# A change to a kernel

A Trainium2 kernel in raw Bass. Each change is traced through the code before it is run; then its result is given, and at the end why.

## The inputs

From the reference program:

~~~python
kernel_name = 'mk_adj_resnorm_d4_adj_256_a24c0c'
~~~

The reference program's inputs, by name, type and shape:

~~~text
x: float32 [4096, 256]
adj: int32 [4096, 4096]
L0_gnn_W: float32 [4, 256, 64]
L0_gnn_a: float32 [4, 128, 1]
L1_gnn_W: float32 [256, 256]
L1_gnn_a1: float32 [64]
L1_gnn_a2: float32 [64]
L2_gnn_W: float32 [256, 256]
L2_gnn_a_src: float32 [256, 1]
L2_gnn_a_dst: float32 [256, 1]
L2_gnn_W_bcdt: float32 [256, 384]
L2_gnn_b_bcdt: float32 [384]
L2_gnn_abp_w: float32 [128, 256]
L2_gnn_abp_b: float32 [256]
L2_gnn_cp_w: float32 [128, 1]
L2_gnn_cp_b: float32 [1]
L2_gnn_W_hz: float32 [256, 1024]
L2_gnn_b_hz: float32 [1024]
L2_gnn_out_w: float32 [512, 256]
L2_gnn_out_b: float32 [256]
L2_gnn_fe1_w: float32 [256, 512]
L2_gnn_fe1_b: float32 [512]
L2_gnn_fe_ln_g: float32 [512]
L2_gnn_fe_ln_b: float32 [512]
L2_gnn_fe2_w: float32 [512, 256]
L2_gnn_fe2_b: float32 [256]
L2_gnn_A: float32 [128]
L2_gnn_D: float32 [1]
L2_gnn_g1_w: float32 [512, 512]
L2_gnn_g1_b: float32 [512]
L2_gnn_g_ln_g: float32 [512]
L2_gnn_g_ln_b: float32 [512]
L2_gnn_g2_w: float32 [512, 256]
L2_gnn_g2_b: float32 [256]
L2_gnn_ln_g: float32 [256]
L2_gnn_ln_b: float32 [256]
L3_gnn_W: float32 [256, 256]
L3_gnn_b: float32 [256]
L3_gnn_a: float32 [256, 1]
~~~

## The kernel

This version passes the check below. Parts that the changes do not touch are left out, as marked.

~~~python
from contextlib import ExitStack
import concourse.bass as bass
from concourse import mybir
ds = bass.ds
ALU = mybir.AluOpType
ACT = mybir.ActivationFunctionType
AX = mybir.AxisListType
RMAX = bass.bass_isa.ReduceOp.max
F32 = mybir.dt.float32
BF16 = mybir.dt.bfloat16
FP8 = mybir.dt.float8e4
U8 = mybir.dt.uint8
# ... lines 13 to 16 left out
F = 256
T = N // P
QT = 4
QUADS = T // QT
H = 4
# ... lines 22 to 27 left out
NG = N // GI
# ... lines 29 to 38 left out
PACKED_FIRST = QUADS
# ... lines 40 to 45 left out
CREDIT = 2
# ... lines 47 to 74 left out
    def settle(self):
        self.start += self.local
        self.base, self.local = self.start, 0
    def leave(self, trips):
        assert self.local == self.per, (self.local, self.per)
        self.start += trips * self.per
        self.base, self.local = self.start, 0
    def next(self):
        self.local += 1
        return self.base + self.local
def gnn_kernel(nc, A, out, last_layer=3):
    with ExitStack() as ctx:
        def sb(name, shape, dt=F32):
            return ctx.enter_context(nc.sbuf_tensor(name, shape, dt))
        def sem(name):
            return ctx.enter_context(nc.semaphore(name))
        packed = sb("packed", [P, Q, N // 4], U32)
        x = sb("x", [P, T, F])
        hv = sb("hv", [P, T, F + 1])
        h = hv[:, :, 0:F]
        values = sb("values", [P, 2, T, 2 * KW], BF16)
        above = sb("above", [P, 2, Q, GI], FP8)
        rings = sb("rings", [P, CHUNK * 2 * C + 2 * (2 * Q * WORDS)], U32)
        ring = rings[:, CHUNK * 2 * C:].rearrange("p (o s q w) -> p o s q w", o=2, s=2, q=Q)
        edge = rings[:, 0:2 * Q * WORDS].rearrange("p (s q w) -> p s q w", s=2, q=Q)
        pos = ring[:, 0]
        neg = ring[:, 1]
        srow = sb("srow", [P, 2, GI])
        arena = sb("arena", [P, T * F])
        weights = sb("weights", [P, 2, F + 2 * H])
        avec = sb("avec", [P, 2, F])
        bvec = sb("bvec", [P, F])
        scores = sb("scores", [P, 2 * H, T])
        kscores = sb("kscores", [P, H, T])
        kpass = sb("kpass", [P, 2, T])
        emul = sb("emul", [P, 2, H, T])
        cmul = sb("cmul", [P, 2, H, T])
        zrow = sb("zrow", [P, 3, H, T])
        smax = sb("smax", [P, 2, H])
        srcT = sb("srcT", [P, P])
        sums = sb("sums", [P, 2, GT, 2, C])
        quot = sb("quot", [P, 3, GT, C])
        vtmp_pool = sb("vtmp_pool", [P, 2, CHUNK, C])
        vtmp_dve = rings[:, 0:CHUNK * 2 * C].bitcast(F32).rearrange("p (a n c) -> p a n c", a=2, c=C)
        prod = neg[:, :].rearrange("p s q w -> p (s q w)").bitcast(F32)[:, 0:2 * F].rearrange("p (s f) -> p s f", s=2)
        lnst2 = sb("lnst", [P, 2, QT, 16])
        lnst = lnst2[:, 0]
        exponents = sb("exponents", [P, 1 + GT])
        minus_half, minus_one = exponents[:, 0:1], exponents[:, 1:1 + GT].unsqueeze(2)
        credits = sb("credits", [P, 16])
        ident = sb("ident", [P, P])
        powers = sb("powers", [P, BITS, P], BF16)
        adj_in = arena[:, 0:4096].bitcast(I32).rearrange("p (s n) -> p s n", s=2)
        adj_bf = arena[:, 4096:6144].bitcast(BF16).rearrange("p (s n) -> p s n", s=2)
# ... lines 129 to 136 stand in the diff
                self.view, self.at = view, 0
            def take(self, *shape):
                n = 1
                for d in shape:
                    n *= d
                piece = self.view[:, self.at:self.at + n]
                self.at += n
                assert self.at <= self.view.shape[1]
                names = "abc"[:len(shape)]
                if len(shape) == 1:
                    return piece
                return piece.rearrange(f"p ({' '.join(names)}) -> p {' '.join(names)}", **dict(zip(names, shape)))
        room = Room(arena[:, :])
        m_fe1, m_fe2 = room.take(2, DI), room.take(4, F)
        m_bdtc, m_abp = room.take(2, 2 * SD + 1), room.take(F)
        m_hz, m_out = room.take(2, 2 * DI), room.take(4, F)
        m_g1 = room.take(4, DI)
        room = Room(vroom[:, 0:T * KW])
        m_g2 = room.take(4, F)
        row = {name: room.take(w) for name, w in (("fe1_b", DI), ("g1_b", DI), ("out_b", F), ("fe2_b", F),
                                                  ("g2_b", F), ("ln_g", F))}
        x4 = room.take(4 * EI)
        wide_e, hs2 = room.take(ET, DI), room.take(2, ET, F)
        uT = x4.rearrange("p (b n) -> p b n", b=4)
        bdt = x4[:, 0:ET * 2 * SD].rearrange("p (t c) -> p t c", t=ET)
        dt_exp = x4[:, ET * 2 * SD:ET * 3 * SD].rearrange("p (t c) -> p t c", t=ET)
        w_c, row_A, row_bc, row_cp = (x4[:, i * SD:(i + n) * SD] for i, n in ((0, 2), (2, 1), (3, 1), (4, 1)))
        w_c = w_c.rearrange("p (k c) -> p k c", k=2)
        room = Room(vroom[:, T * KW:])
        w2 = room.take(DEPTH, GI)
        henh, diff, base = room.take(2, ET, F), room.take(ET, F), room.take(ET, F)
        gate, z_tanh = room.take(ET, F), room.take(2, EI)
        rroom = rings[:, :].bitcast(F32)
        attn = rroom[:, 2 * Q * WORDS:2 * Q * WORDS + 2 * GT * VW].rearrange("p (o t f) -> p o t f", o=2, t=GT)
        wide_g = Room(sums[:, :, :, :, :].rearrange("p a t k c -> p (a t k c)")).take(ET, DI)
        wide_tanh = Room(vtmp_pool[:, :, :, :].rearrange("p a n c -> p (a n c)")).take(4, EI)
        wideT = Room(above[:, :, :, :].rearrange("p s q n -> p (s q n)").bitcast(F32)).take(4, EI)
        room = Room(quot[:, :, :, :].rearrange("p a t c -> p (a t c)"))
        hsT, baT = room.take(2, EI), room.take(EI)
        whT = powers[:, :, :].bitcast(F32).rearrange("p k n -> p (k n)").rearrange("p (k n) -> p k n", k=2)
        z_part = avec[:, :, :]
# ... lines 178 to 206 left out
        s_w = sem("weights_loaded")
# ... lines 208 to 213 left out
        s_dve = sem("dve_chain")
        s_pool = sem("pool_chain")
        s_elulow = sem("elu_low")
        s_eluadd = sem("elu_added")
        s_eluexp = sem("elu_exp")
# ... lines 219 to 243 left out
        s_quot = sem("quotients_made")
# ... lines 245 to 271 left out
        def _(sp):
# ... lines 273 to 331 left out
            def e_matrices():
                sp.wait_ge(s_packed, T * 2 + CREDIT)
# ... lines 334 to 340 left out
            def e_rows():
                sp.wait_ge(s_unit, (H + H - 1) * UNITS + CREDIT)
# ... lines 343 to 365 left out
            for l in range(4):
# ... lines 367 to 370 left out
                if l < min(3, last_layer):
# ... lines 372 to 381 left out
                if l == last_layer:
                    break
            with sp.Fori(0, QUADS) as q:
                sp.wait_ge(s_xmade, q * QT + (T * NORMS[4] + QT))
                sp.dma_start(out[ds(q * (QT * P), QT * P), :].rearrange("(t p) f -> p t f", p=P),
                             x[:, ds(q * QT, QT), :]).then_inc(s_out, 16)
            sp.wait_ge(s_out, 16 * QUADS)
# ... lines 389 to 410 left out
        def chunk_of(c):
            return (vtmp_dve, vtmp_pool)[c % 2], c // FIRST_CHUNKS, c % FIRST_CHUNKS * CHUNK
# ... lines 413 to 415 left out
        def _(pool):
            chain = Chain(s_pool)
            pool.memset(exponents[:, 1:1 + GT], -1.0)
            for i, signal in enumerate((s_quot, s_quot)):
# ... lines 420 to 431 left out
            def make_rstd(l, q, st=lnst):
                pool.wait_ge(s_var, q + (NORMS[l] * QUADS + 1))
                pool.nop(nofuse=True)
                pool.tensor_scalar(st[:, :, 8:9], st[:, :, 7:8], EPS, None, ALU.add).then_inc(s_pool, 1)
                pool.wait_ge(s_pool, chain.next())
                pool.tensor_tensor(st[:, :, 9:10], st[:, :, 8:9],
                                   minus_half.unsqueeze(2).to_broadcast([P, QT, 1]), ALU.pow)\
                    .then_inc(s_rstd, 1)
            def rstd_of_quads(l):
                for q in range(QUADS):
# ... lines 442 to 447 left out
            def quotient(l, p, g, par):
# ... lines 449 to 451 left out
                if l < 3:
# ... lines 453 to 459 left out
                    pool.tensor_tensor(quot[:, 2], quot[:, 0], quot[:, 1], ALU.add).then_inc(s_pool, 1)
# ... lines 461 to 479 left out
                done.then_inc(s_quot, 1)
            def attention(l):
# ... lines 482 to 484 left out
                for p in range(H if l < 3 else H - 1):
                    links = per_group - (0 if p < H - 1 else VALUE_LINKS * kinds)
                    if p < H - 1:
                        pool.wait_ge(s_unit, p * UNITS + (CREDIT + TURN[l] * H * UNITS))
# ... lines 489 to 496 left out
                    def next_values(g):
                        for kind in range(kinds):
                            made = value_parts(pool, chain, vtmp_pool, kind, g * GT, GT, p + 1, 1 - p % 2)
# ... lines 500 to 525 left out
                make_rstd(4, QUADS - 1)
                chain.settle()
            def rstd(stats, waits, at, signal):
                pool.wait_ge(waits, at)
                pool.nop(nofuse=True)
                pool.tensor_scalar(stats[:, 8:9], stats[:, 7:8], EPS, None, ALU.add).then_inc(s_pool, 1)
# ... lines 532 to 534 left out
            def dense2():
# ... lines 536 to 540 left out
                def finish(j):
                    tile = o_diff[j // (EG - 1)]
                    for t in range(ET):
# ... lines 544 to 546 left out
                        pool.tensor_tensor(tile[:, t, :], tile[:, t, :], row["ln_b"], ALU.add).then_inc(s_pool, 1)
                        xt = x[:, j * ET + t, :]
                        pool.wait_ge(s_pool, chain.next())
                        pool.tensor_tensor(xt, xt, tile[:, t, :], ALU.add).then_inc(E.x, 1)
                def parts(j):
# ... lines 552 to 556 left out
                    pool.tensor_tensor(o_base[b], henh[:, j % 2], hs2[:, j % 2], ALU.add).then_inc(E.parts, 1)
                def fuse(j):
                    b = j // (EG - 1)
                    pool.wait_ge(E.gate, j + 1)
                    pool.tensor_scalar(o_gate[b], o_gate[b], 0.5, 0.5, ALU.mult, ALU.add).then_inc(s_pool, 1)
# ... lines 562 to 565 left out
                    pool.tensor_tensor(o_diff[b], o_diff[b], o_base[b], ALU.add).then_inc(E.fused, 1)
# ... lines 567 to 578 left out
                    if 2 <= i:
                        fuse(i - 2)
                rstds(2, EG - 3, E.f_var, E.f_rstd)
                finish(EG - 3)
                pool.wait_ge(E.x, (EG - 2) * ET)
                parts(EG - 2)
                rstds(3, EG - 3, E.l_var, E.l_rstd)
                rstds(1, EG - 2, E.g_var, E.g_rstd)
                parts(EG - 1)
                rstds(1, EG - 1, E.g_var, E.g_rstd)
                fuse(EG - 2)
                rstds(2, EG - 2, E.f_var, E.f_rstd)
                finish(EG - 2)
                fuse(EG - 1)
                rstds(3, EG - 2, E.l_var, E.l_rstd)
                rstds(2, EG - 1, E.f_var, E.f_rstd)
                finish(EG - 1)
                rstds(3, EG - 1, E.l_var, E.l_rstd)
                chain.settle()
            for l in range(last_layer + 1):
                if l == 3:
                    dense2()
                if 0 < l < 3:
                    rstd_of_quads(l)
                global_max(l)
                if l != 2:
                    attention(l)
            if last_layer == 2:
                dense2()
            if last_layer < 3:
                rstd_of_quads(last_layer + 1)
        @block.scalar
        def _(act):
            def copy_quad_xT(l, q):
                for half in range(2):
                    act.wait_ge(s_xtps, q * 2 + (l * 2 * QUADS + half + 2))
                    act.activation(xT[:, 2 * half:2 * half + 2].rearrange("p t k n -> p (t k n)"), bank[half][:, :],
                                   ACT.Copy).then_inc(s_xt, 1)
            def copy_quad_h(l, q):
                for i in range(QT):
                    act.wait_ge(s_hps, q * QT + (l * T + i + 1))
# ... lines 620 to 630 stand in the diff
                    act.activation(srcT[:, :], bank[4][:, 0:P], ACT.Copy).then_inc(s_src, 1)
                act.wait_ge(s_shift, l + 1)
                e, c = (m[:, :, :, :].rearrange("p k h t -> p k (h t)") for m in (emul, cmul))
                if l == 2:
                    act.activation(b_col, emul[:, 0, 0, :], ACT.Exp)
                    act.activation(emul[:, 1, 0, :], emul[:, 0, 0, :], ACT.Exp, scale=SLOPES[2]).then_inc(s_exps, 1)
                elif l < 3:
                    act.activation(e[:, 1], e[:, 0], ACT.Exp, scale=SLOPES[l])
                    act.activation(e[:, 0], e[:, 0], ACT.Exp)
                    act.activation(c, c, ACT.Exp).then_inc(s_exps, 1)
                else:
                    act.activation(emul[:, 0, 0, :], emul[:, 0, 0, :], ACT.Exp).then_inc(s_exps, 1)
            def first_casts(l):
                before = first_values_until(l) - first_chunks(l)
                for pair in range(0, first_chunks(l), 2):
                    for c in (pair, pair + 1):
                        vtmp, kind, j0 = chunk_of(c)
                        act.wait_ge(s_vbig, before + c + 1)
                        act.activation(first_part(kind, j0, 0), vtmp[:, 0], ACT.Copy).then_inc(s_vcast, 1)
                    for c in (pair, pair + 1):
                        vtmp, kind, j0 = chunk_of(c)
                        act.wait_ge(s_vrest, before + c + 1)
                        act.activation(first_part(kind, j0, 1), vtmp[:, 1], ACT.Copy).then_inc(s_vcast, 1)
            def attention(l):
                with act.Fori(0, H // 2) as pp:
                    for slot in range(2):
                        p = pp * 2 + slot
                        act.activation(kpass[:, slot:slot + 1, :], kscores[:, ds(p, 1), :], ACT.Copy)\
                            .then_inc(s_kpass, 1)
                        act.wait_ge(s_kpass, p + (l * H + 1))
                        act.nop(nofuse=True)
                        with act.Fori(0, NG // 2) as gg:
                            for par in range(2):
                                act.wait_ge(s_srow[par], (p * (NG // 2) + gg + (l * H * NG // 2 + 1)) * 16)
                                act.nop(nofuse=True)
                                for k in range(BITS):
                                    act.wait_ge(s_sides, (p * NG + gg * 2) * BITS
                                                + (l * H * UNITS + par * BITS + k - 1 + CREDIT))
                                    act.nop(nofuse=True)
                                    for q in range(Q):
                                        last = act.activation(
                                            above[:, k % 2, q, :], srow[:, par, :], ACT.Relu, scale=BIG,
                                            bias=kpass[:, slot, q * BITS + k:q * BITS + k + 1], saturate=False)
                                    last.then_inc(s_above, 1)
            def row_exp(g):
                act.wait_ge(E.shifted, g + 1)
                act.activation(srow[:, g % 2, :], srow[:, g % 2, :], ACT.Exp, scale=B2 / 2).then_inc(E.rowexp, 1)
            def relu(m):
# ... lines 679 to 685 left out
                act.activation(w2[:, m % DEPTH, :], srow[:, g % 2, :], ACT.Relu, scale=b_col[:, jt:jt + 1],
# ... lines 687 to 699 left out
            def dense2():
                act.wait_ge(E.ready, 1)
                def gates(i, b):
# ... lines 703 to 708 left out
                    act.activation(z_tanh[:, b % 2, :], ps[:, EI:2 * EI], ACT.Tanh, scale=0.5,
                                   bias=c_hz_half[:, b:b + 1]).then_inc(E.z, 1)
                def linear(half, ps, gain, shift, lin, tanh, made):
                    for b in (2 * half, 2 * half + 1):
                        src = ps[:, (b % 2) * EI:(b % 2 + 1) * EI]
                        act.activation(lin[:, b, :], src, ACT.Identity, scale=gain[:, b:b + 1],
                                       bias=shift[:, b:b + 1])
                        last = act.activation(tanh[:, b, :], src, ACT.Tanh, scale=gain[:, b:b + 1],
                                              bias=shift[:, b:b + 1])
                    last.then_inc(made, 1)
                def scale_rows(g):
                    act.wait_ge(E.inv, g + 1)
                    for it in range(GT):
                        tile = attn[:, g % 2, it, 0:F]
                        last = act.activation(tile, tile, ACT.Copy, scale=inv2[:, g % 2, it:it + 1])
# ... lines 724 to 735 left out
                def gate_tanh(j):
                    tile = o_gate[j // (EG - 1)]
                    act.wait_ge(E.gate_in, j + 1)
                    act.activation(tile, tile, ACT.Tanh, scale=0.5).then_inc(E.gate, 1)
# ... lines 740 to 755 left out
                for i in range(EG):
                    old, j, g = 2 <= i, i - 2, i // 2
                    for slot in range(SLOTS):
# ... lines 759 to 768 left out
                        if slot == 4:
                            for t in range(ET):
                                act.wait_ge(E.top, i * ET + t + 1)
                                act.activation(dt_exp[:, t, :], bdt[:, t, SD:2 * SD], ACT.Exp,
# ... lines 773 to 791 left out
                            if i % 2 == 1:
                                copy_bank(g, 1)
                            if old:
                                act.wait_ge(E.g_silu, (j + 1) * 2)
                            elif i > 0:
                                act.wait_ge(E.e_silu, i * 2)
                            for half, ps in ((0, ps_b), (1, ps_a)):
                                act.wait_ge(E.n8, i * 2 + half + 1)
                                linear(half, ps, fe_gain, fe_shift, wideT, wide_tanh, E.e_lin)
                        if slot == 15:
                            if i % 2 == 1:
                                copy_bank(g, 2)
                            for b in (2, 3):
                                gates(i, b)
                copy_bank(NG - 1, GT - 1)
                scale_rows(NG - 1)
                copy_xT(0)
                copy_xT(1)
                comb(EG - 2)
                comb(EG - 1)
                copy_h(0)
                tanh3(0)
                act.wait_ge(E.e_silu, EG * 2)
                g_linear(EG - 2)
                copy_h(1)
                copy_xT(2)
                copy_xT(3)
                tanh3(1)
                gate_tanh(EG - 2)
                g_linear(EG - 1)
                for r in (2, 3):
                    copy_h(r)
                    tanh3(r)
                    copy_xT(r + 2)
                gate_tanh(EG - 1)
                for r in range(4, EG):
                    copy_h(r)
                    if r + 2 < EG:
                        copy_xT(r + 2)
                    tanh3(r)
            for l in range(last_layer + 1):
# ... lines 833 to 846 stand in the diff
                    first_casts(l)
                if l < 2:
                    attention(l)
# ... lines 850 to 856 stand in the diff
        def _(pe):
            def dense(l, q):
                for half in range(2):
                    for i in (2 * half, 2 * half + 1):
                        if l > 0:
                            pe.wait_ge(s_xmade, q * QT + (NORMS[l] * T + i + 1))
                        for k in range(2):
                            last = pe.transpose(bank[half][:, (i % 2 * 2 + k) * P:(i % 2 * 2 + k + 1) * P],
                                                x[:, q * QT + i, k * P:(k + 1) * P], ident[:, :])
                    last.then_inc(s_xtps, 1)
                pe.wait_ge(s_h, q * QT + (l * T + 1))
                width = F + 2 * H
                for i in range(QT):
                    pe.wait_ge(s_xt, q * 2 + (l * 2 * QUADS + i // 2 + 1))
                    for k in range(2):
                        last = pe.matmul(bank[2 + i][:, 0:width], xT[:, i, k, :], weights[:, k, 0:width],
                                         start=(k == 0), stop=(k == 1))
                    last.then_inc(s_hps, 1)
            def pack(t):
                for half in range(2):
                    pe.wait_ge(s_adjbf, t * 2 + half + 1)
                    pe.wait_ge(s_packed, t * 2 + (half + 1))
                    pe.nop(nofuse=True)
                    for q in range(2):
                        for k in range(BITS):
                            j = q * BITS + k
                            last = pe.matmul(bank[6 + half][:, q * P:(q + 1) * P],
                                             adj_bf[:, half, j * P:(j + 1) * P], powers[:, k, :],
                                             start=(k == 0), stop=(k == BITS - 1))
                    last.then_inc(s_packmm, 1)
            def src_rows(l):
                pe.wait_ge(s_h, T * (l + 1) + 1)
                pe.transpose(bank[4][:, 0:P], scores[:, 0:H, :].rearrange("p h t -> p (h t)"), ident[:, :])\
                    .then_inc(s_srcps, 1)
            def group(l, slot, par, at, packing=None):
                for k in range(BITS):
                    pe.wait_ge(s_sides, at * BITS + (TURN[l] * H * UNITS + k + 1 + CREDIT))
                    pe.nop(nofuse=True)
                    for q in range(Q):
                        v = values[:, slot, q * BITS + k, :]
                        first, final = (k == 0 and q == 0), (k == BITS - 1 and q == Q - 1)
                        for it in range(GT):
                            acc = bank[GT * par + it]
                            rows = slice(it * P, (it + 1) * P)
                            if l < 3:
                                pe.matmul(acc[:, 0:KW], pos[:, k % 2, q, :].bitcast(FP8)[:, rows], v[:, 0:KW],
                                          start=first, stop=final, skip_group_check=True)
                                last = pe.matmul(acc[:, KW:2 * KW], neg[:, k % 2, q, :].bitcast(FP8)[:, rows],
# ... lines 905 to 1130 left out
            for l in range(last_layer + 1):
                if l == 3:
                    dense2()
                if l < 3:
                    pe.wait_ge(s_wfix, l + 1)
                    for q in range(QUADS):
# ... lines 1137 to 1141 left out
                if l != 2:
                    attention(l)
            if last_layer == 2:
                dense2()
        @block.vector
        def _(dve):
            chain = Chain(s_dve)
            def fold_weights(l):
                dve.wait_ge(s_w, loaded_weights[l])
                for k in range(2):
                    for s in range(2):
                        if l < 3:
                            product = prod[:, s, :]
                            dve.tensor_tensor(product, weights[:, k, 0:F], avec[:, s, :], ALU.mult).then_inc(s_dve, 1)
                            dve.wait_ge(s_dve, chain.next())
                            col = F + s * H
                            if l < 2:
                                dve.tensor_reduce(weights[:, k, col:col + H],
                                                  product.rearrange("p (h d) -> p h d", h=H), AX.X, ALU.add)\
                                    .then_inc(s_dve, 1)
                                dve.wait_ge(s_dve, chain.next())
                            else:
                                dve.tensor_reduce(weights[:, k, col:col + 1], product,
                                                  AX.X, ALU.add).then_inc(s_dve, 1)
                                dve.wait_ge(s_dve, chain.next())
                chain.settle()
                dve.memset(credits[:, 8 + l:9 + l], 0.0).then_inc(s_wfix, 1)
            def convert(t):
                for half in range(2):
                    dve.wait_ge(s_adj[half], (t + 1) * 16)
                    dve.wait_ge(s_packmm, t * 2 + (half + 1))
                    dve.tensor_scalar(adj_bf[:, half, :], adj_in[:, half, :], 0, None, ALU.is_gt)\
                        .then_inc(s_adjbf, 1)
            def store_packed(t):
                for half in range(2):
                    dve.wait_ge(s_packmm, t * 2 + (half + 1 + CREDIT))
                    dve.tensor_copy(packed_bytes[:, 2 * half:2 * half + 2, ds(t * P, P)],
                                    bank[6 + half][:, 0:2 * P].rearrange("p (q n) -> p q n", q=2))\
                        .then_inc(s_packed, 1)
            def pack(t):
                convert(t)
# ... lines 1183 to 1194 stand in the diff
                    dve.wait_ge(s_dve, chain.next())
            def quad_stats(l, q):
                st = lnst2[:, q % 2]
                for i in range(QT):
                    last = dve.bn_stats(st[:, i, 0:6], x[:, q * QT + i, :])
                last.then_inc(s_dve, 1)
                dve.wait_ge(s_dve, chain.next())
                for i in range(QT):
                    last = dve.bn_aggr(st[:, i, 6:8], st[:, i, 0:6])
                last.then_inc(s_var, 1)
            def normalize(l, q):
                st = lnst2[:, q % 2]
                dve.wait_ge(s_rstd, q + (NORMS[l] * QUADS + 1))
                for i in range(QT):
                    xt = x[:, q * QT + i, :]
                    dve.tensor_scalar(xt, xt, st[:, i, 6:7], st[:, i, 9:10], ALU.subtract, ALU.mult)\
                        .then_inc(s_xmade, 1)
            def between(l):
# ... lines 1213 to 1219 stand in the diff
            def first_values(l):
                before = first_values_until(l) - first_chunks(l)
                for pair in range(0, first_chunks(l), 2):
                    both = (pair, pair + 1)
                    for c in both:
                        vtmp, kind, j0 = chunk_of(c)
                        big = vtmp[:, 0]
                        e = emul[:, kind, 0:1, j0:j0 + CHUNK].rearrange("p a n -> p n a")
                        dve.tensor_copy(big[:, :, D:C], e)
                        dve.tensor_tensor(big[:, :, 0:D], h[:, j0:j0 + CHUNK, 0:D], e.to_broadcast([P, CHUNK, D]),
                                          ALU.mult).then_inc(s_vbig, 1)
                    for c in both:
                        vtmp, kind, j0 = chunk_of(c)
                        dve.wait_ge(s_vcast, 2 * (before + c - c % 2) + c % 2 + 1)
                        dve.tensor_tensor(vtmp[:, 1], vtmp[:, 0], first_part(kind, j0, 0), ALU.subtract)\
                            .then_inc(s_vrest, 1)
                    for c in both:
                        vtmp, kind, j0 = chunk_of(c)
                        dve.wait_ge(s_vcast, 2 * (before + c - c % 2) + c % 2 + 3)
                        dve.tensor_tensor(first_part(kind, j0, 2), vtmp[:, 1], first_part(kind, j0, 1), ALU.subtract)\
                            .then_inc(s_vfirst, 1)
                dve.wait_ge(s_vfirst, first_values_until(l))
            def constants2():
                dve.wait_ge(E.rows, E_ROWS)
                dve.tensor_tensor(row["b_bdt"][:, SD:], row["b_bdt"][:, SD:], row_A, ALU.add)
                dve.tensor_tensor(w_c, w_c, row_cp.unsqueeze(1).to_broadcast([P, 2, SD]), ALU.mult)
                dve.tensor_tensor(row_bc, row_bc, row_cp, ALU.mult)
                dve.tensor_scalar(ln_half, ln_full, 0.5, None, ALU.mult)
                dve.tensor_scalar(c_d_twice, c_d, 2.0, None, ALU.mult)
                dve.tensor_scalar(c_hz_half, c_hz[:, 4:8], 0.5, None, ALU.mult)
                dve.tensor_scalar(c_one, c_cp, 1.0, None, ALU.add).then_inc(s_dve, 1)
                dve.wait_ge(s_dve, chain.next())
                dve.wait_ge(E.weights, E_WEIGHTS)
                for k in range(2):
                    dve.tensor_reduce(m_bdtc[:, k, 2 * SD:2 * SD + 1], w_c[:, k, :], AX.X, ALU.add)
                dve.tensor_reduce(ecol[:, 30:31], row_bc, AX.X, ALU.add).then_inc(s_dve, 1)
                dve.wait_ge(s_dve, chain.next())
                dve.tensor_tensor(c_one, c_one, ecol[:, 30:31], ALU.add).then_inc(E.ready, 1)
            def stats2():
                dve.wait_ge(s_h, T * 3 + 1)
                dve.tensor_reduce(smax[:, 0, 0:1], scores[:, H:H + 1, :], AX.X, ALU.max).then_inc(s_pmax, 1)
# ... lines 1261 to 1271 left out
            def shift_row(g):
                dve.wait_ge(s_srow[g % 2], (g // 2 + (H * NG + 1)) * 16)
                dve.nop(nofuse=True)
                dve.tensor_scalar(srow[:, g % 2, :], srow[:, g % 2, :], smax[:, 1, 0:1], ROW_CAP, ALU.add, ALU.min)\
# ... lines 1276 to 1286 left out
            def weigh(m):
# ... lines 1288 to 1291 left out
                dve.scalar_tensor_tensor(out=w2[:, m % DEPTH, :], in0=w2[:, m % DEPTH, :],
                                         scalar=c_pos[:, jt:jt + 1], in1=edge[:, unit % 2, q, :].bitcast(FP8),
                                         op0=ALU.add, op1=ALU.mult).then_inc(E.w, 1)
# ... lines 1295 to 1300 left out
            def stats(l):
# ... lines 1302 to 1324 left out
                dve.tensor_tensor(z, src, top, ALU.add).then_inc(s_dve, 1)
# ... lines 1326 to 1336 left out
            def sum_parts(l, half, slot, it):
                kinds = 2 if l < 3 else 1
                parts = bank[GT * half + it][:, 0:kinds * KW].rearrange("p (k a c) -> p k c a", k=kinds, a=PARTS)
                return dve.tensor_reduce(sums[:, slot, it, 0:kinds, :], parts, AX.X, ALU.add)
            def banks_ready(l, count):
                dve.wait_ge(s_unit, count * BITS + (TURN[l] * H * UNITS + CREDIT))
                dve.wait_ge(s_quot, count + (TURN[l] * H * NG + CREDIT - 1))
            def evacuate(l, half, slot, count):
                banks_ready(l, count)
                for it in range(GT):
                    last = sum_parts(l, half, slot, it)
                last.then_inc(s_sums, 1)
            LINKS = {0: 2 * BITS, 1: 2 * BITS, 3: 0}
            def output_norm(q, k):
                xq, hq = (m[:, ds(q * QT, QT), :] for m in (x, h))
                if k == 2:
                    dve.wait_ge(s_quot, q + (3 * H * NG - NG + 1 + CREDIT))
                    dve.tensor_tensor(xq, xq, hq, ALU.add).then_inc(s_dve, 1)
                elif k == 3:
                    dve.wait_ge(s_dve, chain.next())
                    dve.nop(nofuse=True)
                    for i in range(QT):
                        last = dve.bn_stats(lnst[:, i, 0:6], x[:, ds(q * QT + i, 1), :].squeeze(1))
                    last.then_inc(s_dve, 1)
                elif k == 4:
                    dve.wait_ge(s_dve, chain.next())
                    dve.nop(nofuse=True)
                    for i in range(QT):
                        last = dve.bn_aggr(lnst[:, i, 6:8], lnst[:, i, 0:6])
                    last.then_inc(s_var, 1)
                elif k in (6, 7):
                    dve.wait_ge(s_rstd, q + (NORMS[4] * QUADS + 1))
                    for i in (0, 1) if k == 6 else (2, 3):
                        xt = x[:, ds(q * QT + i, 1), :]
                        dve.tensor_scalar(xt, xt, lnst[:, i, 6:7], lnst[:, i, 9:10], ALU.subtract, ALU.mult)\
                            .then_inc(s_xmade, 1)
            def group(l, g, gg, par, banks_before, packing=None, norm=None, at_once=False):
# ... lines 1374 to 1377 left out
                for k in range(BITS):
# ... lines 1379 to 1382 left out
                    if l == 3:
                        dve.wait_ge(s_unit, unit - 1 + CREDIT)
                        dve.tensor_scalar(edge[:, r], words, shift[0], ONE, shift[1], ALU.bitwise_and)\
                            .then_inc(s_sides, 1)
                    else:
# ... lines 1388 to 1391 left out
                        dve.wait_ge(s_unit, unit - 1 + CREDIT)
# ... lines 1393 to 1395 left out
                        dve.tensor_tensor(neg[:, r], edge[:, r], pos[:, r], ALU.bitwise_xor).then_inc(s_sides, 1)
                    if l == 3 or at_once:
                        if k == (1 if packing is None else 0) and banks_before is not None:
                            evacuate(l, banks_before, 1 - par, g)
# ... lines 1400 to 1406 left out
                        convert(packing + k // 2)
                    if packing is not None and k % 2 == 1:
                        store_packed(packing + k // 2)
                    if norm is not None:
                        output_norm(norm, k)
            def one_pass(l, p, first=0):
                with dve.Fori(first, NG // 2) as gg:
                    for par in range(2):
                        group(l, p * NG + gg * 2 + par, gg, par, 1 - par)
            def attention(l):
                if l == 0:
                    for begin, end in ((0, PACKING // 2), (PACKING // 2, NG // 2)):
                        with dve.Fori(begin, end) as gg:
                            for par in range(2):
                                group(0, gg * 2 + par, gg, par, 0,
                                      gg * (2 * GT) + (PACKED_FIRST + par * GT) if begin == 0 else None,
                                      at_once=True)
                    evacuate(0, 0, 1, NG)
                    group(0, NG, 0, 0, None)
                    group(0, NG + 1, 0, 1, 0)
                    one_pass(0, 1, 1)
                    with dve.Fori(2, H) as p:
                        one_pass(0, p)
                elif l < 3:
                    with dve.Fori(0, H) as p:
                        one_pass(l, p)
                else:
                    with dve.Fori(0, H - 1) as p:
                        one_pass(l, p)
                    last_pass = (H - 1) * NG
                    for par in range(2):
                        group(3, last_pass + par, 0, par, 1 - par)
                    with dve.Fori(1, NG // 2) as gg:
                        for par in range(2):
                            group(3, gg * 2 + (last_pass + par), gg, par, 1 - par, norm=gg * 2 + (par - 2))
                    chain.leave(NG - 2)
                    evacuate(3, 1, 1, H * NG)
                    for q in (QUADS - 2, QUADS - 1):
                        for k in range(BITS):
                            output_norm(q, k)
                    chain.settle()
# ... lines 1448 to 1454 stand in the diff
                def stats(tile, st, signal):
                    dve.bn_stats(st[:, 0:6], tile).then_inc(s_dve, 1)
                    dve.wait_ge(s_dve, chain.next())
                    dve.bn_aggr(st[:, 6:8], st[:, 0:6]).then_inc(signal, 1)
                def wide_in(n, ps_made, ps, tile, bias, added, st, signal):
                    dve.wait_ge(ps_made, n + 1)
                    dve.tensor_tensor(tile, ps, row[bias], ALU.add).then_inc(added, 1)
                    dve.wait_ge(added, n + 1)
                    stats(tile, st, signal)
                def norm(n, rstd_made, tile, st, signal):
                    dve.wait_ge(rstd_made, n + 1)
                    dve.tensor_scalar(tile, tile, st[:, 6:7], st[:, 9:10], ALU.subtract, ALU.mult).then_inc(signal, 1)
                def silu(n, linear_made, half, lin, tanh, made):
                    dve.wait_ge(linear_made, n + 1)
                    b = slice(2 * half, 2 * half + 2)
                    dve.scalar_tensor_tensor(out=lin[:, b, :], in0=tanh[:, b, :], scalar=1.0,
                                             in1=lin[:, b, :], op0=ALU.add, op1=ALU.mult).then_inc(made, 1)
                def gated(i, b):
                    dve.wait_ge(E.z, i * 4 + b + 1)
                    dve.scalar_tensor_tensor(out=z_part[:, b % 2, :], in0=z_tanh[:, b % 2, :], scalar=1.0,
                                             in1=z_part[:, b % 2, :], op0=ALU.add, op1=ALU.mult).then_inc(s_dve, 1)
                    dve.wait_ge(s_dve, chain.next())
                    dve.scalar_tensor_tensor(out=uT[:, b, :], in0=z_part[:, b % 2, :], scalar=c_d_twice,
                                             in1=uT[:, b, :], op0=ALU.add, op1=ALU.mult).then_inc(E.uT, 1)
                def fused_stats(j):
                    dve.wait_ge(E.fused, j + 1)
                    for t in range(ET):
                        stats(o_diff[j // (EG - 1)][:, t, :], est[:, 2, t, :], E.f_var)
                def fused_norm(j):
                    for t in range(ET):
                        norm(j * ET + t, E.f_rstd, o_diff[j // (EG - 1)][:, t, :], est[:, 2, t, :], E.f_norm)
                def x_stats(j):
                    dve.wait_ge(E.x, (j + 1) * ET)
                    for t in range(ET):
                        stats(x[:, j * ET + t, :], est[:, 3, t, :], E.l_var)
                def x_norm(j):
                    for t in range(ET):
                        norm(j * ET + t, E.l_rstd, x[:, j * ET + t, :], est[:, 3, t, :], E.l_norm)
                def inverses(g):
                    dve.wait_ge(E.raw, (g + 1) * GT)
                    dve.reciprocal(inv2[:, g % 2, :].unsqueeze(2), attn[:, g % 2, :, F:VW]).then_inc(E.inv, 1)
                def hs2_of(i):
# ... lines 1497 to 1500 left out
                    dve.scalar_tensor_tensor(out=made, in0=ps_d.rearrange("p (t f) -> p t f", t=ET),
                                             scalar=0.5, in1=both("out_b"), op0=ALU.mult, op1=ALU.add)\
# ... lines 1503 to 1507 left out
                def henh_of(i):
# ... lines 1509 to 1511 left out
                    dve.tensor_tensor(henh[:, i % 2], ps_b.rearrange("p (t f) -> p t f", t=ET),
                                      both("fe2_b"), ALU.add).then_inc(E.henh, 1)
# ... lines 1514 to 1523 left out
                def gate_in(j):
                    b = j // (EG - 1)
                    dve.wait_ge(E.o4, j + 1)
                    dve.tensor_tensor(o_gate[b], ps_o4[b].rearrange("p (t f) -> p t f", t=ET), both("g2_b"), ALU.add)\
                        .then_inc(E.gate_in, 1)
                def tanh_in(r):
# ... lines 1530 to 1532 left out
                    dve.tensor_tensor(low3[r % 2], h[:, r * ET:(r + 1) * ET, :],
                                      bvec[:, :].unsqueeze(1).to_broadcast([P, ET, F]), ALU.add).then_inc(E.l_in, 1)
                def tanh_scores(r):
# ... lines 1536 to 1539 left out
                    made = dve.tensor_reduce(scores3[:, 0, r * ET:(r + 1) * ET], low3[r % 2], AX.X, ALU.add)
# ... lines 1541 to 1546 left out
                for i in range(EG):
                    old, j, g = 2 <= i, i - 2, i // 2
                    for slot in range(SLOTS):
# ... lines 1550 to 1559 left out
                        if slot == 3:
                            for t, ps in ((0, ps_d), (1, ps_a)):
                                dve.wait_ge(E.n2, i * ET + t + 1)
                                dve.tensor_tensor(one_c[:, t:t + 1], ps[:, 2 * SD:2 * SD + 1], c_one, ALU.add)
                                dve.tensor_tensor(bdt[:, t, :], ps[:, 0:2 * SD], row["b_bdt"], ALU.add)\
# ... lines 1565 to 1587 left out
                        if slot == 8:
                            dve.wait_ge(E.n4, i + 1)
                            for b in range(2):
                                last = dve.scalar_tensor_tensor(out=hsT[:, b, :], in0=ps_d[:, b * EI:(b + 1) * EI],
                                                                scalar=c_abp[:, b:b + 1], in1=whT[:, b, :],
                                                                op0=ALU.add, op1=ALU.mult)
# ... lines 1594 to 1637 left out
                g_silu(EG - 1)
                tanh_scores(2)
                tanh_in(3)
                fused_stats(EG - 2)
                tanh_scores(3)
                fused_norm(EG - 2)
                gate_in(EG - 1)
                tanh_in(4)
                tanh_scores(4)
                x_stats(EG - 2)
                tanh_in(5)
                fused_stats(EG - 1)
                tanh_scores(5)
                x_norm(EG - 2)
                tanh_in(6)
                fused_norm(EG - 1)
                tanh_scores(6)
                for r in (7, 8):
                    tanh_in(r)
                    tanh_scores(r)
                x_stats(EG - 1)
                tanh_in(9)
                x_norm(EG - 1)
                tanh_scores(9)
                for r in range(10, EG):
                    tanh_in(r)
                    tanh_scores(r)
                chain.settle()
            for i, signal in enumerate((s_sides, s_sides, s_h, s_packed, s_packed)):
                dve.memset(credits[:, 3 + i:4 + i], 0.0).then_inc(signal, 1)
            for it in range(GT):
                dve.memset(bank[it][:, :], 0.0)
                last = dve.memset(bank[GT + it][:, :], 0.0)
            last.then_inc(s_const, 1)
            dve.memset(credits[:, 2:3], 0.0).then_inc(s_sums, 1)
            for l in range(last_layer + 1):
                if l == 3:
                    dense2()
                else:
                    fold_weights(l)
                if l == 0:
# ... lines 1679 to 1685 stand in the diff
                else:
                    stats(l)
                    attention(l)
# ... lines 1689 to 1695 stand in the diff
    import concourse.bacc as _bacc
    from concourse import mybir as _mybir
    from concourse.bass_utils import run_bass_kernel_spmd as _run
    nc = _bacc.Bacc("TRN2", target_bir_lowering=False, num_devices=1)
    arrays, args = {}, {}
    for name, a in inputs.items():
        a = _np.ascontiguousarray(a)
        arrays[f"in_{name}_dram"] = a
        args[name] = nc.dram_tensor(f"in_{name}_dram", a.shape, _mybir.dt.from_np(a.dtype),
                                    kind="ExternalInput").ap()
    out = nc.dram_tensor("out_0_dram", (N, F), F32, kind="ExternalOutput").ap()
    gnn_kernel(nc, args, out)
    r = _run(nc, [arrays], core_ids=[0])
    return r.results[0]["out_0_dram"]
~~~

## The check

Each version is built for the chip and then run in the instruction-level simulator with its race detector on. The run must end, and the outputs must be finite and agree with the reference within bounds. A version can fail by a data race, a semaphore race, a deadlock, NaN or inf, wrong values, a read of memory that it has not written, or a refusal by the build. The simulator fills memory that was never written with NaN and refuses most reads of bytes that still belong to an earlier tile.

## Change 1, to the kernel above

~~~diff
--- before.py
+++ after.py
@@ -129,8 +129,8 @@
         packed_bytes = packed[:, :, :].bitcast(U8)
         vroom = values[:, :, :, :].rearrange("p s t c -> p (s t c)").bitcast(F32)
         tiles_room = vroom[:, T * KW:]
-        ex0, ex1, xT = (tiles_room[:, i * QT * F:(i + 1) * QT * F] for i in range(3))
-        ex = [m.rearrange("p (t f) -> p t f", t=QT) for m in (ex0, ex1)]
+        xT = tiles_room[:, 0:QT * F]
+        ex = [vroom[:, i * QT * F:(i + 1) * QT * F].rearrange("p (t f) -> p t f", t=QT) for i in range(3)]
         xT = xT.rearrange("p (t k n) -> p t k n", t=QT, k=2)
         class Room:
             def __init__(self, view):
@@ -620,11 +620,12 @@
                     act.activation(h[:, q * QT + i, :], bank[2 + i][:, 0:F], ACT.Copy)
                     act.activation(scores[:, :, q * QT + i], bank[2 + i][:, F:F + 2 * H], ACT.Copy).then_inc(s_h, 1)
             def elu_exp(q):
-                if q >= 2:
-                    act.wait_ge(s_eluadd, q - 1)
-                act.activation(ex[q % 2], h[:, q * QT:(q + 1) * QT, :], ACT.Relu, scale=-1.0).then_inc(s_elulow, 1)
+                act.wait_ge(s_quot, H * NG - NG + CREDIT + q + 1)
+                if q >= 3:
+                    act.wait_ge(s_eluadd, q - 2)
+                act.activation(ex[q % 3], h[:, q * QT:(q + 1) * QT, :], ACT.Relu, scale=-1.0).then_inc(s_elulow, 1)
                 act.wait_ge(s_elulow, q + 1)
-                act.activation(ex[q % 2], ex[q % 2], ACT.Exp, scale=-1.0).then_inc(s_eluexp, 1)
+                act.activation(ex[q % 3], ex[q % 3], ACT.Exp, scale=-1.0).then_inc(s_eluexp, 1)
             def stats(l):
                 if l < 3:
                     act.wait_ge(s_srcps, l + 1)
@@ -833,14 +834,13 @@
                 if l == 3:
                     dense2()
                 if l == 1:
-                    act.wait_ge(s_quot, H * NG + CREDIT)
-                    elu_exp(0)
-                    elu_exp(1)
+                    for q in range(3):
+                        elu_exp(q)
                 if l < 3:
                     for q in range(QUADS):
+                        if l == 1 and q + 3 < QUADS:
+                            elu_exp(q + 3)
                         copy_quad_xT(l, q)
-                        if l == 1 and q + 2 < QUADS:
-                            elu_exp(q + 2)
                         copy_quad_h(l, q)
                 stats(l)
                 if l != 2:
@@ -850,7 +850,6 @@
             if last_layer == 2:
                 dense2()
             if last_layer == 0:
-                act.wait_ge(s_quot, H * NG + CREDIT)
                 for q in range(QUADS):
                     elu_exp(q)
         @block.tensor
@@ -1183,12 +1182,13 @@
                 store_packed(t)
             def add_to_x(l, q):
                 xq, hq = (m[:, q * QT:(q + 1) * QT, :] for m in (x, h))
+                dve.wait_ge(s_quot, l * H * NG - NG + CREDIT + q + 1)
                 if l == 1:
                     dve.wait_ge(s_eluexp, q + 1)
-                    dve.scalar_tensor_tensor(out=ex[q % 2], in0=ex[q % 2], scalar=-1.0, in1=hq, op0=ALU.add,
+                    dve.scalar_tensor_tensor(out=ex[q % 3], in0=ex[q % 3], scalar=-1.0, in1=hq, op0=ALU.add,
                                              op1=ALU.max).then_inc(s_dve, 1)
                     dve.wait_ge(s_dve, chain.next())
-                    dve.tensor_tensor(xq, xq, ex[q % 2], ALU.add).then_inc(s_eluadd, 1)
+                    dve.tensor_tensor(xq, xq, ex[q % 3], ALU.add).then_inc(s_eluadd, 1)
                     dve.wait_ge(s_eluadd, q + 1)
                 else:
                     dve.tensor_tensor(xq, xq, hq, ALU.add).then_inc(s_dve, 1)
@@ -1213,7 +1213,9 @@
                 for q in range(QUADS):
                     add_to_x(l, q)
                     quad_stats(l, q)
-                    if q > 0:
+                    if q == 0:
+                        evacuate(l - 1, 1, 1, H * NG)
+                    else:
                         normalize(l, q - 1)
                 normalize(l, QUADS - 1)
                 chain.settle()
@@ -1448,7 +1450,6 @@
                     return
                 if LINKS[l]:
                     chain.leave(H * NG)
-                evacuate(l, 1, 1, H * NG)
             def dense2():
                 def both(name):
                     return row[name].unsqueeze(1).to_broadcast([P, ET, F])
@@ -1679,7 +1680,6 @@
                     with dve.Fori(0, QUADS) as t:
                         pack(t)
                 elif l < 3:
-                    dve.wait_ge(s_quot, l * H * NG + CREDIT)
                     between(l)
                 if l == 2:
                     stats2()
@@ -1689,7 +1689,6 @@
             if last_layer == 2:
                 dense2()
             if last_layer < 2:
-                dve.wait_ge(s_quot, (last_layer + 1) * H * NG + CREDIT)
                 between(last_layer + 1)
 def kernel(**inputs):
     import numpy as _np
~~~

### Trace

**1. The diff, hunk by hunk.**
- Line 129: `xT` moves to `tiles_room[:, 0:QT * F]`. `ex` becomes three tiles at `vroom[:, i * QT * F:(i + 1) * QT * F]`.
- Line 620: `elu_exp` gains a wait on `s_quot`, uses `ex[q % 3]`, and waits `s_eluadd >= q - 2` from q = 3.
- Line 833: the ScalarE wait `s_quot >= H * NG + CREDIT` goes. Three `elu_exp` calls lead, and `elu_exp(q + 3)` precedes `copy_quad_xT`.
- Line 850: the same wait goes for `last_layer == 0`.
- Line 1183: `add_to_x` gains a per-quad `s_quot` wait and uses `ex[q % 3]`.
- Line 1213: `evacuate(l - 1, 1, 1, H * NG)` runs in `between` at q = 0.
- Line 1448: that `evacuate` leaves the end of VectorE `attention`.
- Lines 1679 and 1689: the whole-layer `s_quot` waits before `between` go.

**2. Sizes.** `adj_in` holds two halves of 2048 int32 from `arena[:, 0:4096]`, which points to N = 4096, T = 32, QUADS = 8. `output_norm` pairs one `s_quot` count with one quad, so NG = 8 and GT = 4. `src_rows` transposes H × T = 128 columns into P columns, which agrees. Layer 0 has 32 groups, numbered 0 to 31, and the last pass is 24 to 31. With `CREDIT = 2`, the quotient of group G raises `s_quot` to G + 3.

**3. Where `ex` and `xT` land.** `values` is [P, 2, T, 2·KW] bf16, so each slot is T·KW floats. `vroom[:, 0:T * KW]` is slot 0 and `tiles_room` is slot 1. The old code cut three tiles of QT·F = 1024 floats from slot 1, so a slot holds at least 3072 floats. The new `ex[0..2]` cover floats 0 to 3071, all inside slot 0. `xT` takes the first 1024 floats of slot 1. The two do not overlap.

**4. Who last uses slot 0?** GpSimd writes pass p + 1 into slot `1 - p % 2`, so pass p uses slot p % 2. Pass 2 reads slot 0 and pass 3 reads slot 1. `elu_exp(0)` waits `s_quot >= 32 - 8 + 2 + 0 + 1 = 27`, the quotient of group 24. That quotient follows the evacuation of group 24, whose `banks_ready` waits `s_unit` for the matmuls up to group 24. Matmuls complete in program order, as the Trainium skill, TensorE: Matmul & The Clock Gate, states. Every pass-2 read of slot 0 is therefore finished before ScalarE writes `ex[0]`.

**5. Is `xT` written too early?** `copy_quad_xT(1, 0)` writes slot 1, which pass 3 reads. It waits `s_xtps`, raised by transposes that come after all attention matmuls in TensorE order. That wait closes the question.

**6. Reads of `h`.** `elu_exp(q)` and `add_to_x(1, q)` wait for 27 + q, so 27 at q = 0, 30 at q = 3 and 34 at q = 7. The last value equals the old `H * NG + CREDIT`. For l = 2 the wait is 59 + q, ending at 66. The form matches `output_norm`'s `q + (3 * H * NG - NG + 1 + CREDIT)`: quad q's head-3 quotient is the count waited for. The lines where `quotient` writes `h` are left out.

**7. The moved evacuation: deadlock?** `evacuate(0, 1, 1, 32)` sums group 31. It waits `s_unit >= 32 * BITS + 2` and `s_quot >= 33`, the quotient of group 30.
- Group 30 was evacuated inside group 31's VectorE body, so GpSimd reaches 33 without help from `between`.
- `add_to_x(1, 0)` needs 27 and `s_eluexp >= 1`. ScalarE reaches `elu_exp(0)` after its attention, whose last waits are on `s_sides` values raised inside VectorE attention.
- After the evacuation GpSimd makes quotient 31 (34), then starts `rstd_of_quads(1)`.
- VectorE's `normalize(1, 0)` comes after the evacuation, so its `s_rstd` wait can be met.

No cycle forms here.

**8. The ScalarE ring.** The order is `elu_exp` 0, 1, 2, 3, then xT(0), h(0), `elu_exp(4)`, xT(1), and so on.
- `elu_exp(3)` rewrites `ex[0]` after `s_eluadd >= 1`, raised by the last reader, `tensor_tensor(xq, xq, ex[0])`.
- `elu_exp(4)` needs `s_eluadd >= 2`, which on ScalarE only needs `elu_exp(1)`.
- `elu_exp(7)` needs 5 and rewrites `ex[1]`, last read by add 4.
- VectorE's `add_to_x(1, 4)` needs `elu_exp(4)`, which sits behind h(0). That copy needs `normalize(1, 0)`, issued after add 1.
- add 7 needs h(3), hence `normalize(1, 3)`, issued after add 4.

Each dependency points backwards in VectorE order. `copy_quad_h(1, q)` overwrites `h` quad q after `s_xmade` for that quad, which follows add q and `elu_exp(q)`.

**9. PSUM banks after the move.** The late evacuation reads `bank[GT * 1 + it]`, banks 4 to 7. TensorE's `dense(1, 0)` writes banks 0 to 5, and its first transpose waits `s_xmade`, raised by `normalize(1, 0)`. That instruction is later on VectorE than the four `tensor_reduce` reads, with add 1 and its `s_dve` waits between them. Those waits are on later instructions of a strict FIFO queue, as the Trainium skill, PSUM — Partial Sum Buffer, describes it. The matmuls into banks 4 and 5 also wait `s_xt`. ScalarE touches no PSUM bank until `s_xtps`.

**10. `fold_weights` now follows the last group directly.** The VectorE loop runs `fold_weights(l)` before `between(l)`. Before the change, `evacuate(l, 1, 1, H * NG)` stood between the last `group` and `fold_weights(1)`. Its wait `s_unit >= 32 * BITS + CREDIT` covered every matmul of group 31. That wait now comes after `fold_weights`.

What does `fold_weights` write? `product = prod[:, s, :]`, and `prod` is `neg[:, :]` bitcast to fp32, floats 0 to 2·F − 1 = 511. These lie at the start of the `neg` ring. With Q = 4 (two halves of two in `store_packed`) and GI = 512 fp8 values, a slot is 2048 bytes, so `prod` is exactly slot 0 of `neg`.

**11. Who reads `neg` slot 0 last?** TensorE's `group` reads `neg[:, k % 2, q, :]`. With BITS = 8 (32 tiles over Q = 4), slot 0 is last read at k = 6 of group 31.
- The last printed VectorE wait on TensorE is `dve.wait_ge(s_unit, unit - 1 + CREDIT)` in the k = 7 unit.
- In a two-slot ring that wait frees the slot about to be rewritten. It covers k = 5, the previous user of slot 1, and not k = 6.
- The definition of `unit` is left out. The two `s_sides` credits and `act.wait_ge(s_sides, ... k - 1 + CREDIT)` show the same two-slot pattern.
- The deferred evacuation inside group 31 waits only for group 30's units.
- `fold_weights` opens with `dve.wait_ge(s_w, loaded_weights[l])`, a DMA count. The lines that gate that weight load are left out.

`weights` was last read by TensorE in `dense(0, ·)`, and no printed line ties its reload to the end of attention. The first `tensor_tensor(product, ...)` therefore has no printed wait behind the k = 6 matmuls, and writes bytes they read. The same gap recurs at `fold_weights(2)`.

**12. Weighing.** The `ex` and `xT` placement, the `s_quot` counts, the ScalarE ring and the PSUM banks each close on a quoted wait, and no deadlock cycle appears. One fault stands. The removed `evacuate` carried the only printed wait ordering TensorE's last reads of `neg` slot 0 before VectorE's write of `prod` in `fold_weights(1)`. It is met at the turn from layer 0 to layer 1, before any later effect on values. The forecast is a data race on `rings` between TensorE and VectorE.

Verdict before the run: it fails with a data race (chance of passing: 14 in 100).

### Result

The version failed with a data race.

~~~text
RaceCondition: Single-core race (core 0)
WRITE(rings) without proper synchronization with prior op READ(rings) which is PE instruction #9288, but this WRITE is only synchronized with PE instructions through #9286.
Prior Instruction I-10902 :  PE Matmult out=[dt.float32@bank4_set+195:[[512, 128], [1, 195]]] in=[dt.bfloat16@values_set+15015:[[24960, 128], [1, 195]], dt.float8e4@rings_set+8256:[[12352, 128], [1, 128]]] start_tensor_calc=False stop_tensor_calc=False tile_size=(128, 128) tile_position=(0, 0) 
Current Instruction I-17985 : DVE TensorTensor wait:S[weights_loaded]>=304 out=[dt.float32@rings_set+2064:[[3088, 128], [1, 256]]] in=[dt.float32@weights_set:[[528, 128], [1, 256]], dt.float32@avec_set:[[512, 128], [1, 256]]] op=AluOpType.mult  update:S[dve_chain]++1
~~~

## Trying a fix

Step 11 found this fault: PE #9288 reads `rings_set+8256` bytes, while the DVE write at `rings_set+2064` floats starts there too and is synchronized only through #9286. The repair supplies the missing `s_unit` wait in `fold_weights`, for layers 1 and 2, which alone follow attention and write `prod`.

~~~diff
--- before.py
+++ after.py
@@ -1148,4 +1148,6 @@
             def fold_weights(l):
                 dve.wait_ge(s_w, loaded_weights[l])
+                if 0 < l < 3:
+                    dve.wait_ge(s_unit, H * NG * BITS + (TURN[l - 1] * H * UNITS + CREDIT))
                 for k in range(2):
                     for s in range(2):
~~~

The new wait has the `s_unit` count of the removed evacuation, so every matmul of the last group is finished before `prod` is written. VectorE has already issued all sides for that group, so TensorE can reach the count, and `chain` is untouched. The guard keeps `TURN` to keys 0 and 1. The remaining risk is a second fault hidden behind this one, likely in left-out lines that leaned on the old evacuation or the old `s_quot` waits. Chance of passing: 84 in 100.

The patched version passed the check.

The run confirms that the `s_unit` wait in `fold_weights` ends the race and lets every wait be met; the patched version was not run on a chip. The patch cures the fault. It also covers the k = 7 unit, one more than `prod` needs, so the first products no longer overlap the last group's matmuls. The deferred evacuation stays. The same gap at `fold_weights(2)` is closed too, but no run tested it alone.

## Why change 1 failed

The rule is that engines order each other only through semaphores, as the Trainium skill, Trainium Architecture — The Big Picture, states. Before the change, the `banks_ready` wait of `evacuate(l, 1, 1, H * NG)` at the end of `attention` protected the products of `fold_weights`. A chip is exposed too: fp32 products can overwrite mask bytes that TensorE has yet to read.

The trace in hindsight. Steps 10 and 11 decided it, and both hold.

The message confirms KW = 195, a `values` row of 24960 bf16, and a 2048-byte slot (3088 − 2064 = 1024 words for two slots).

Step 11 rested on the left-out definition of `unit` and on the left-out gate of the weight load. The message bears on both: synchronization ends at #9286, two instructions before the read, which fits a wait ending at k = 5, and `weights_loaded` adds no later order. Steps 2 and 6 inferred sizes and the `h` writes from left-out lines. The repeat at `fold_weights(2)` was never reached without a wait.

To carry over. When a block containing a cross-engine wait is moved later, list what now runs before it on that engine, check which buffers those instructions read or write, and check whether another wait still orders each access that conflicts with another engine's. Include scratch views such as `prod` that alias a ring another engine may still be reading.
